# A change to a kernel

A Trainium2 kernel in raw Bass. Each change is traced through the code before it is run; then its result is given, and at the end why.

## The inputs

From the reference program:

~~~python
kernel_name = 'mk_prb_d1_jaxref_r8_616b84'
~~~

The reference program's inputs, by name, type and shape:

~~~text
L0_attn_x: float32 [4, 512, 128]
L0_attn_w_qkv: float32 [384, 128]
L0_attn_w_proj: float32 [128, 128]
L0_attn_b_proj: float32 [128]
L0_attn_rel_bias_table: float32 [32, 16]
L0_ffn_q_nw: float32 [255, 128]
L0_ffn_q_nb: float32 [255]
L0_ffn_q_w1: float32 [256, 128, 16]
L0_ffn_q_b1: float32 [256, 16]
L0_ffn_q_w2: float32 [256, 16, 128]
L0_ffn_q_b2: float32 [256, 128]
L0_ffn_k_nw: float32 [255, 128]
L0_ffn_k_nb: float32 [255]
L0_ffn_k_w1: float32 [256, 128, 16]
L0_ffn_k_b1: float32 [256, 16]
L0_ffn_k_w2: float32 [256, 16, 128]
L0_ffn_k_b2: float32 [256, 128]
L0_ffn_v_nw: float32 [255, 128]
L0_ffn_v_nb: float32 [255]
L0_ffn_v_w1: float32 [256, 128, 16]
L0_ffn_v_b1: float32 [256, 16]
L0_ffn_v_w2: float32 [256, 16, 128]
L0_ffn_v_b2: float32 [256, 128]
L0_ffn_f_nw: float32 [255, 128]
L0_ffn_f_nb: float32 [255]
L0_ffn_f_w1: float32 [256, 128, 16]
L0_ffn_f_b1: float32 [256, 16]
L0_ffn_f_w2: float32 [256, 16, 128]
L0_ffn_f_b2: float32 [256, 128]
~~~

## The kernel

This version passes the check below. Parts that the changes do not touch are left out, as marked.

~~~python
from contextlib import ExitStack
import concourse.bass as bass
from concourse import mybir
F32 = mybir.dt.float32
F32R = mybir.dt.float32r
BF16 = mybir.dt.bfloat16
I32 = mybir.dt.int32
ALU = mybir.AluOpType
ACT = mybir.ActivationFunctionType
X = mybir.AxisListType.X
P = 128
NB, NS = 4, 512
KT = NS // P
NT = NB * KT
H, D = 16, 8
HG = 4
HR = P // HG
NG = H // HG
BUCKETS = 32
SAT = 92
WIN = P + 2 * SAT
STRIP = 2 * NS - P
LEAVES, LW, NODES = 256, 16, 256
LB = P // LW
BLK = LEAVES // LB
TILES = NT + BLK
GT = 4
LOGIT_BANKS = (2, 3, 4, 5, 6, 7, 0, 1)
GROUPS = TILES // GT
NTREE = 3
TF = 3
ROW = P + 1
WROW = 2 * P + 1
U = HG * KT
LAG = 4
SLOTS = U + LAG
EARLY = 2
WEIGH_AT = 6
EPS_LN, EPS_SD = 1e-5, 1e-5
LOWEST = -3.0e38
C_ID, C_LQ, C_LK, C_HEAD, C_ONE, C_LEAF, C_B8, C_T, C_REV, C_N = 0, 128, 129, 130, 134, 138, 139, 171, 172, 300
CREDIT = {"ks": 1, "km": 1, "max": 2, "acc": 1, "osb": 1, "pv": 8, "p2": 17, "ot": 1, "pr": 1, "at": 1, "ex": 2,
          "yl": 1, "hr": 1, "hh": 1, "hm": 1, "mk": 1, "yy": 1, "st": 16}
STEPS = NB * NG
STAGE_AT = {"x": 0, "h": 2, "m": 3, "y": 5}
EVERY = 4
QK_FROM, ATT_FROM, ROUTE_FROM, F_FROM = 150, 167, 209, 252
ATT_PE, ATT_DVE, ATT_ACT = {"s": 0, "p": 2, "o": 4}, {"s": 0, "o": 4}, {"s": 1, "p": 2}
def slot_of(n, at):
    return n * SLOTS + at
def stages(slot_):
    found = []
    for what, d in STAGE_AT.items():
        for first, start, count in ((0, 0, NTREE * GROUPS), (NTREE * GROUPS, F_FROM, GROUPS)):
            k, rest = divmod(slot_ - start - d, EVERY)
            if rest == 0 and 0 <= k < count:
                found.append((what, first + k))
    return found
def qk_at(slot_):
    t, rest = divmod(slot_ - QK_FROM, 2)
    return [t] if rest == 0 and 0 <= t < 2 * NB else []
def attend(delays, slot_):
    return [(k, i) for i in range(NT) for k, d in reversed(delays.items()) if ATT_FROM + 5 * i // 2 + d == slot_]
def window(kt):
    return max(0, P * kt - SAT), min(NS, P * kt + P + SAT)
def backward(a):
    (step, n), (one, cols) = a.ap
    return bass.AP(tensor=a.tensor, offset=a.offset + one * (cols - 1), ap=[[step, n], [-one, cols]])
def build(nc, x, wq, wk, wv, wp, bp, table, onehot, cf, cb, nw, nb, wl, b2, out):
    bias_hi = nc.dram_tensor("bias_hi", [H, 2 * NS], F32).ap()
    bias_lo = nc.dram_tensor("bias_lo", [H, 2 * NS], F32).ap()
    bias_bf = nc.dram_tensor("bias_bf", [H, 2 * NS], BF16).ap()
    xs = [nc.dram_tensor(f"xs{t}", [TILES * P, ROW], F32).ap() for t in range(2)]
    ys = [nc.dram_tensor(f"ys{t}", [TILES * P, P], F32).ap() for t in range(NTREE)]
    ctx = ExitStack()
    with ctx:
        def sb(name, shape, dt=F32):
            return ctx.enter_context(nc.sbuf_tensor(name, shape, dt))
        xnT = sb("xnT", [P, NB * NS])
        u_hi = sb("u_hi", [P, H, WIN], F32R)
        u_lo = sb("u_lo", [P, H, WIN], F32R)
        strip = sb("strip", [P, H, STRIP], BF16)
        qs = sb("qs", [P, 2, NS], F32R)
        km = sb("km", [P, 2, HG, NS], F32R)
        ks = sb("ks", [P, NS])
        pt = sb("pt", [P, 2, HG, NS])
        osb = sb("osb", [P, NS])
        v_all = sb("v_all", [P, NT, P])
        v_aug = sb("v_aug", [P, 2, KT, HG, HR])
        b_pT = sb("b_pT", [P, NS])
        mx = sb("mx", [P, KT, P])
        att = sb("att", [P, KT, P])
        attT = sb("attT", [P, NS])
        acc = sb("acc", [P, NT, P])
        wq_s = sb("wq_s", [P, NG, P])
        wk_s = sb("wk_s", [P, NG, P])
        wv_s = sb("wv_s", [P, P])
        wp_s = sb("wp_s", [P, P])
        rc = sb("rc", [P, KT, HG])
        far = sb("far", [P, 2, H])
# ... lines 101 to 141 left out
        ps = ctx.enter_context(nc.psum_tensor("ps", [P, 8, NS], F32))
        OB, WB = 4, 6
        BB = {"x": 5, "h": 5, "m": 7, "y": 7}
        FB = (BB["x"], BB["m"])
        VB = LOGIT_BANKS[0:4]
        PJ = (1, 0)
        bank = lambda i: ps[:, i, :]
        S = {n: ctx.enter_context(nc.semaphore(n)) for n in (
            "d_ew0 d_ew1 d_ew2 d_ew3 d_x d_c d_w d_u d_b d_f d_z d_n d_sc z_mx pl tab_in d_far aug lkc mxc "
            "sl tick rt_in rt_out ones ln_m ln_r ln_sub ln_sq ln_out xT_ps xT_sb xnT_sb tab_ps tab_sb v_ps v_sb lg bit oh5 rk rt id wsc "
            "proj p1 mt p2 pv ot at pr h ex osb ats vr qs ks km max qs2 rc norm acc "
            "lx0 lx1 lw0 lw1 st xT xTs hh hr mk hm yy yl d_nf yT_ps yT_sb "
            "g_y g_b g_o0 g_o1 g_o2 g_o3 t_ps t_sb s_ps s_mx s_ex pT_ps pT_sb o_ps y_sb y_add dv d_out").split()}
        LX, LW_ = (S["lx0"], S["lx1"]), (S["lw0"], S["lw1"])
        block = ctx.enter_context(nc.Block())
        @block.sync
        def _(sp):
            for n, k in CREDIT.items():
                sp.sem_inc(S[n], k)
            sp.dma_start(acc[:], x.rearrange("b (t p) c -> p (b t) c", p=P)).then_inc(S["d_x"], 16)
            sp.dma_start(cst[:], cf).then_inc(S["d_c"], 16)
            sp.dma_start(cbt[:], cb).then_inc(S["d_c"], 16)
# ... lines 164 to 191 left out
            def rows(n):
                t, m = divmod(n, GROUPS)
                sp.dma_start(xl[:, n % 2], xs[t % 2][m * GT * P:(m + 1) * GT * P, :].rearrange("(t p) c -> p t c", p=P)
                             ).then_inc(LX[n % 2], 16)
            def blocks(n):
                return [sp.value_load(ew[0:1, n * GT + k:n * GT + k + 1], min_val=0, max_val=4 * BLK - 1) for k in range(GT)]
            def weights(block_of, par):
                for k, e in enumerate(block_of):
                    sp.dma_start(wt[:, par, k, :], wl[bass.ds(e, 1), :, :].rearrange("a p c -> p (a c)")).then_inc(LW_[par], 16)
            def turn(n, last):
                if n + 2 < last:
                    t = (n + 2) // GROUPS
                    if (n + 2) % GROUPS == 0:
                        sp.wait_ge(S[f"d_ew{t}"], 16)
                        sp.wait_ge(S["d_sc"], 16 * NT * (t + 1))
# ... lines 207 to 210 left out
                    weights(block_of, n % 2)
                t, m = divmod(n, GROUPS)
                sp.wait_ge(S["yl"], n + 1 + CREDIT["yl"])
                sp.dma_start(ys[t % NTREE][m * GT * P:(m + 1) * GT * P, :].rearrange("(t p) c -> p t c", p=P), yl[:]
# ... lines 215 to 217 left out
            for n in range(2):
                rows(n)
                weights(blocks(n), n)
            for n in range(NTREE * GROUPS):
                turn(n, NTREE * GROUPS)
            sp.wait_ge(S["s_ex"], KT)
            sp.dma_start(nw_f, nw[:, TF, :]).then_inc(S["d_nf"], 16)
# ... lines 225 to 229 left out
            sp.wait_ge(S["y_sb"], NT)
            for n in range(NTREE * GROUPS, NTREE * GROUPS + 2):
                weights(blocks(n), n % 2)
            sp.wait_ge(S["d_sc"], 16 * NT * (TF + 1))
            for n in range(NTREE * GROUPS, NTREE * GROUPS + 2):
                rows(n)
            for n in range(NTREE * GROUPS, (NTREE + 1) * GROUPS):
                turn(n, (NTREE + 1) * GROUPS)
            for b in range(NB):
                sp.wait_ge(S["y_add"], b + 1)
                sp.wait_ge(S["acc"], b + 1 + CREDIT["acc"])
                sp.dma_start(out[b].rearrange("(t p) c -> p t c", p=P), acc[:, b * KT:(b + 1) * KT, :]).then_inc(S["d_out"], 16)
            sp.wait_ge(S["d_out"], 16 * NB)
        @block.gpsimd
        def _(pool):
            pool.memset(flat(mx[:]), 0.0).then_inc(S["z_mx"], 1)
            pool.memset(xr[:, :, P:ROW], 0.0).then_inc(S["ones"], 1)
            pool.memset(v_aug[:].rearrange("p a b c d -> p (a b c d)"), 1.0).then_inc(S["ones"], 1)
            done = [0]
            def settle(ins):
                done[0] += 1
                ins.then_inc(S["pl"], 1)
                pool.wait_ge(S["pl"], done[0])
            G = nc.gpsimd
            def far_rows():
                pool.wait_ge(S["d_far"], 32)
                pool.wait_ge(S["d_f"], 48)
                G.tensor_tensor(tab_s, tab_s, far[0:BUCKETS, 0, :], ALU.subtract).then_inc(S["tab_in"], 1)
                settle(G.tensor_tensor(fc[:, 0], far[:, 1, :], far[:, 0, :], ALU.subtract))
# ... lines 259 to 264 left out
                for k in range(3):
                    last = G.tensor_copy(fc[HR * k:HR * k + HR, 0], fb[HR * k:HR * k + HR, k])
                    settle(last)
                pool.wait_ge(S["d_c"], 32)
                ident_jr = cst[:, C_ID:C_ID + P].rearrange("p (j r) -> p j r", r=HR)
                settle(G.tensor_tensor(rowm[:], ident_jr[:, 0], ident_jr[:, 1], ALU.add))
# ... lines 271 to 285 left out
                settle(G.memset(kr[96:97, :], 1.0))
                pool.sem_inc(S["aug"], 1)
            def left_rows():
                settle(G.memset(left[:].rearrange("p a b -> p (a b)"), -1.0))
                settle(G.affine_select(left[:], left[:], [[-P, KT], [P, KT - 1]], ALU.is_ge, 0.0,
                                       base=P - SAT - 1, channel_multiplier=-1))
                pool.wait_ge(S["d_z"], 32)
                for k in range(2 * HG):
                    c = HR * (k // 2) + 25 + 3 * (k % 2)
                    G.tensor_copy(mx[:, :, c:c + 3], left[:]).then_inc(S["mxc"], 1)
            def scatter(t):
                pool.wait_ge(S["sl"], t + 1)
                if t >= 2:
                    pool.wait_ge(S["mk"], GROUPS * (t - 1) + CREDIT["mk"])
                for k in range(NT):
                    pool.indirect_dma_start(out=xs[t % 2][:, :], out_offset=bass.IndirectOffsetOnAxis(ap=slot[:, t, k:k + 1], axis=0),
                                            in_=xr[:, k, :], in_offset=None).then_inc(S["d_sc"], 16)
                pool.wait_ge(S["d_sc"], 16 * NT * (t + 1))
            def fetch(dst, src, idx, op, done):
                pool.indirect_dma_start(out=dst, out_offset=None, in_=src[:, :],
                                        in_offset=bass.IndirectOffsetOnAxis(ap=idx, axis=0), compute_op=op).then_inc(done, 16)
            def gather_b2(t):
                for k in range(NT):
                    fetch(yt[:, t, k, :], b2, leaf[:, t, k:k + 1], ALU.bypass, S["g_b"])
            def gather(t):
                pool.wait_ge(S["g_b"], 16 * NT * (t + 1))
                pool.wait_ge(S["st"], 16 * GROUPS * (t + 1) + CREDIT["st"])
                for k in range(NT):
                    fetch(yt[:, t, k, :], ys[t], slot[:, t, k:k + 1], ALU.add, S["g_y"])
                pool.wait_ge(S["g_y"], 16 * NT * (t + 1))
            far_rows()
            pool.wait_ge(S["d_w"], 16 * 5)
            pool.wait_ge(S["ln_sub"], 1)
            pool.wait_ge(S["ln_sq"], 1)
            nc.gpsimd.tensor_tensor(acc[:], acc[:], bpb.unsqueeze(1).to_broadcast([P, NT, P]), ALU.add).then_inc(S["wsc"], 1)
            left_rows()
            scatter(0)
            scatter(1)
            pool.wait_ge(S["id"], NTREE)
            gather_b2(0)
            gather_b2(1)
            scatter(2)
            gather_b2(2)
            for t in range(NTREE):
                gather(t)
            scatter(TF)
            for k in range(NT):
                fetch(xr[:, k, 0:P], b2, leaf[:, TF, k:k + 1], ALU.add, S["g_b"])
            pool.wait_ge(S["g_b"], 16 * NT * (TF + 1))
            pool.wait_ge(S["st"], 16 * GROUPS * (NTREE + 1) + CREDIT["st"])
            for k in range(NT):
                fetch(xr[:, k, 0:P], ys[0], slot[:, TF, k:k + 1], ALU.add, S[f"g_o{k // KT}"])
            for b in range(NB):
                pool.wait_ge(S[f"g_o{b}"], 16 * KT)
                if b < NB - 1:
                    pool.wait_ge(S["acc"], b + 1 + CREDIT["acc"])
                part = slice(b * KT, (b + 1) * KT)
                G.tensor_tensor(acc[:, part], acc[:, part], xr[:, part, 0:P], ALU.add).then_inc(S["y_add"], 1)
        @block.vector
        def _(dve):
            V = nc.vector
            count = [0]
            def then(ins):
                count[0] += 1
                ins.then_inc(S["dv"], 1)
                dve.wait_ge(S["dv"], count[0])
            col = lambda c, n=1: cst[:, c:c + n]
            lg_bank = lambda k: bank(k).rearrange("p (t n) -> p t n", n=NODES)
            HT = NT // 2
            def norm(src, k, diff):
                for half in (slice(0, HT), slice(HT, NT)):
                    then(V.tensor_reduce(st[:, k, half], src[:, half, :], X, ALU.add))
                    then(V.tensor_scalar(st[:, k, half], st[:, k, half], -1.0 / P, None, ALU.mult))
                    dve.sem_inc(S["ln_m"], 1)
                V.tensor_tensor(diff, src, st[:, k, :].unsqueeze(2).to_broadcast([P, NT, P]), ALU.add).then_inc(S["ln_sub"], 1)
                if k == 2:
                    table_low()
                dve.wait_ge(S["ln_sq"], k // 2 + 1)
            rev = ps[0:H, WB - 1:WB + 1, :]
            two = lambda a: a.rearrange("p (a b) -> p a b", a=2)
            def table_high():
                dve.wait_ge(S["tab_ps"], 1)
                V.tensor_copy(two(f_hi), rev).then_inc(S["tab_sb"], 1)
            def table_low():
                dve.wait_ge(S["tab_sb"], 1)
                V.tensor_tensor(two(f_lo), rev, two(f_hi).bitcast(F32), ALU.subtract).then_inc(S["tab_sb"], 1)
                V.tensor_copy(two(f_bf), rev).then_inc(S["tab_sb"], 1)
            def inverse_root(k, nth):
                v, r, e = st[:, k, :], st[:, 6, :], st[:, 7, :]
                dve.wait_ge(S["rt_in"], nth)
                dve.wait_ge(S["rt_out"], nth)
                then(V.reciprocal(r, st[:, 5, :]))
                then(V.tensor_tensor(e, r, r, ALU.mult))
                then(V.tensor_tensor(e, e, v, ALU.mult))
                then(V.tensor_scalar(e, e, -0.5, 1.5, ALU.mult, ALU.add))
                then(V.tensor_tensor(v, r, e, ALU.mult))
            dve.wait_ge(S["d_x"], 16)
            norm(acc[:], 0, tok(t1))
            V.tensor_scalar(st[:, 1, :], st[:, 1, :], 1.0 / P, EPS_LN, ALU.mult, ALU.add).then_inc(S["rt_in"], 1)
            inverse_root(1, 1)
            dve.sem_inc(S["ln_r"], 1)
            dve.wait_ge(S["ln_sub"], 1)
            V.tensor_tensor(tok(t1)[:, 0:HT], tok(t1)[:, 0:HT], st[:, 1, 0:HT].unsqueeze(2).to_broadcast([P, HT, P]), ALU.mult
                            ).then_inc(S["ln_out"], 1)
            table_high()
            dve.wait_ge(S["ln_out"], 2)
            norm(tok(t1), 2, tok(t3))
            V.tensor_scalar(st[:, 3, :], st[:, 3, :], 1.0 / (P - 1), None, ALU.mult).then_inc(S["rt_in"], 1)
            dve.wait_ge(S["rt_out"], 2)
# ... lines 395 to 467 left out
                dve.wait_ge(S["rt"], t + 1)
                yield
                then(V.tensor_tensor(rows, rows, here, ALU.mult))
                then(V.tensor_reduce(st[:, 5, :], rows, X, ALU.add))
                V.tensor_copy(slot[:, t, :], st[:, 5, :])
                if t:
                    dve.wait_ge(S["d_sc"], 16 * NT * t)
                V.tensor_copy(xr[:, :, P], whole[:, 0:NT]).then_inc(S["sl"], 1)
                then(V.tensor_scalar(c(2), c(3), col(C_T), None, ALU.is_le))
                then(V.tensor_reduce(sm[:, 4, 0:1], c(2), X, ALU.add))
                then(V.tensor_scalar(ewc[:, t:t + 1], sm[:, 4, 0:1], float(BLK - 1), float(BLK * t), ALU.min, ALU.add))
                dve.sem_inc(S["id"], 1)
            bits_a = yt[:, 2].rearrange("p a b -> p (a b)").bitcast(BF16).rearrange("p (t n) -> p t n", n=NODES)
            dve.wait_ge(S["d_n"], 32)
            nbs = nodes[:, NTREE * NODES:2 * NTREE * NODES]
            then(V.tensor_scalar(nbs, nbs, -1.0, None, ALU.mult))
            for t in range(NTREE):
                for _ in route(t, nbs[:, t * NODES:(t + 1) * NODES], bits_a, t1, [(k, k) for k in LOGIT_BANKS], (0, 1)):
                    pass
            def split_q(n, par):
                dve.wait_ge(S["h"], 2 * n + 2)
                V.scalar_tensor_tensor(qs[:, par], qs[:, par].bitcast(F32), col(C_LQ), bank(PJ[0]), ALU.mult, ALU.add
                                       ).then_inc(S["qs"], 1)
            def split_k(n, par):
                dve.wait_ge(S["h"], 2 * n + 1)
                dve.wait_ge(S["km"], HG * n + 1)
                V.scalar_tensor_tensor(ks[:], ks[:], lkc[:, 0:1], bank(PJ[1]), ALU.mult, ALU.add).then_inc(S["ks"], 1)
                dve.wait_ge(S["ks"], n + 1 + CREDIT["ks"])
                for j in range(HG):
                    V.tensor_scalar(km[:, par, j], ks[:], hmask[:, j:j + 1], None, ALU.mult).then_inc(S["km"], 1)
            def row_max(n, g, u, banks=2):
                qt, j = divmod(u, HG)
                dve.wait_ge(S["p1"], U * n + u + 1)
                dve.sem_inc(S["tick"], 1)
                b0 = P * qt
                V.tensor_tensor_reduce(out=bank(u % banks), in0=bank(u % banks), in1=strip[:, HG * g + j, b0:b0 + NS],
                                       scale=1.0, scalar=LOWEST, op0=ALU.add, op1=ALU.max,
                                       accum_out=mx[:, qt, HR * j + 24:HR * j + 25]).then_inc(S["max"], 1)
            def sub_max(n, par):
                dve.wait_ge(S["mt"], n + 1)
                V.tensor_tensor(qs[:, par], qs[:, par].bitcast(F32), bank(WB), ALU.subtract).then_inc(S["qs2"], 1)
            def normalise(n, b, g):
                dve.wait_ge(S["ot"], n + 1 + CREDIT["ot"])
                if g == 0:
                    dve.wait_ge(S["at"], b + CREDIT["at"])
                o = bank(WB).rearrange("p (t j r) -> p t j r", t=KT, r=HR)
                V.reciprocal(rc[:], o[:, :, :, D]).then_inc(S["rc"], 1)
                dve.wait_ge(S["rc"], n + 1)
                a = att[:, :, g * HG * D:(g + 1) * HG * D].rearrange("p t (j d) -> p t j d", d=D)
                V.tensor_tensor(a, o[:, :, :, 0:D], rc[:].unsqueeze(3).to_broadcast([P, KT, HG, D]), ALU.mult
                                ).then_inc(S["norm"], 1)
            def add_out(b):
                dve.wait_ge(S["pr"], b + 1 + CREDIT["pr"])
                if b == NB - 1:
                    dve.wait_ge(S["y_add"], NB)
                a = acc[:, b * KT:(b + 1) * KT, :]
                V.tensor_tensor(a, a, bank(WB).rearrange("p (t c) -> p t c", c=P), ALU.add).then_inc(S["acc"], 1)
            def stage(k, n):
                if k == "m":
                    dve.wait_ge(S["mk"], n + 1 + CREDIT["mk"])
                    dve.wait_ge(S["hr"], n + 1 + CREDIT["hr"])
                    dve.wait_ge(S["yy"], n + CREDIT["yy"])
                    V.scalar_tensor_tensor(flat(hm[:]), bank(BB[k]), col(C_LEAF), flat(hr[:]), ALU.is_equal, ALU.mult
                                           ).then_inc(S["hm"], 1)
                elif k == "y":
                    dve.wait_ge(S["yy"], n + 1 + CREDIT["yy"])
                    dve.wait_ge(S["st"], 16 * n + CREDIT["st"])
                    V.tensor_copy(flat(yl[:]), bank(BB[k])).then_inc(S["yl"], 1)
            def route_y():
                for k in range(4):
                    dve.wait_ge(S["yT_ps"], k + 1)
                    V.tensor_copy(yT[:, k * NS:(k + 1) * NS], bank(FB[k % 2])).then_inc(S["yT_sb"], 1)
                    if k % 2:
                        yield
                dve.wait_ge(S["d_nf"], 32)
                then(V.tensor_scalar(nb_f, nb_f, -1.0, None, ALU.mult))
                yield
                yield from route(TF, nb_f, bits_f.bitcast(BF16)[:, 0:NT * NODES].rearrange("p (t n) -> p t n", n=NODES), work_f,
                                 [(k, FB[k % 2]) for k in range(8)], FB)
            def attention(k, i):
                if k == "s":
                    dve.wait_ge(S["s_ps"], i + 1)
                    V.tensor_reduce(st[:, 6, i:i + 1], bank(BB["x"]), X, ALU.max, negate=True).then_inc(S["s_mx"], 1)
                else:
                    dve.wait_ge(S["o_ps"], i + 1)
                    then(V.reciprocal(st[:, 7, i:i + 1], st[:, 5, i:i + 1]))
                    V.scalar_tensor_tensor(xr[:, i, 0:P], ps[:, BB["m"], 0:P], st[:, 7, i:i + 1], xr[:, i, 0:P],
                                           ALU.mult, ALU.add).then_inc(S["y_sb"], 1)
            route_f = route_y()
            def step(n):
                b, g = divmod(n, NG)
                par = g % 2
                nxt = n + 1 < STEPS
                if g > 0:
                    sub_max(n, par)
                if nxt and g > 0:
                    split_k(n + 1, 1 - par)
                    split_q(n + 1, 1 - par)
                for at in range(SLOTS):
                    if at == 2 and g > 0:
                        normalise(n - 1, b, g - 1)
                    if at >= LAG and nxt:
                        row_max(n + 1, (g + 1) % NG, at - LAG)
                    for k, i in stages(slot_of(n, at)):
                        stage(k, i)
                    for k, i in attend(ATT_DVE, slot_of(n, at)):
                        attention(k, i)
                    if slot_of(n, at) >= ROUTE_FROM:
                        next(route_f, None)
                if g == NG - 1:
                    if nxt:
                        sub_max(n + 1, 1 - par)
                    normalise(n, b, g)
                    if n + 2 < STEPS:
                        split_k(n + 2, par)
                        split_q(n + 2, par)
                    add_out(b)
            dve.wait_ge(S["d_u"], 48)
            dve.wait_ge(S["lkc"], 1)
            split_k(0, 0)
            split_q(0, 0)
            dve.wait_ge(S["d_z"], 32)
            for u in range(U):
                row_max(0, 0, u, 4)
            sub_max(0, 0)
            split_k(1, 1)
            split_q(1, 1)
            for n in range(STEPS):
                step(n)
        @block.scalar
        def _(act):
            A = nc.scalar
            def root(nth, k):
                act.wait_ge(S["rt_in"], nth)
                A.activation(st[:, 5, :], st[:, k, :], ACT.Sqrt).then_inc(S["rt_out"], 1)
            for k, (src, diff, dst) in enumerate(((acc, tok(t1), tok(t1)), (tok(t1), tok(t3), xr))):
                for i in range(NT):
                    if i % (NT // 2) == 0:
                        act.wait_ge(S["ln_m"], 2 * k + i // (NT // 2) + 1)
                    last = A.activation(tok(t2)[:, i], src[:, i], ACT.Square, bias=st[:, 2 * k, i:i + 1],
                                        accum_out=st[:, 2 * k + 1, i:i + 1])
                last.then_inc(S["ln_sq"], 1)
                if k == 0:
                    root(1, 1)
                else:
                    root(2, 3)
                    root(3, 3)
                act.wait_ge(S["ln_r"], k + 1)
                act.wait_ge(S["ln_sub"], k + 1)
                for i in range(NT // 2, NT):
                    last = A.activation(dst[:, i, 0:P], diff[:, i], ACT.Copy, scale=st[:, 2 * k + 1, i:i + 1])
                last.then_inc(S["ln_out"], 1)
            for k in range(4):
                act.wait_ge(S["xT_ps"], 4 + k + 1)
                A.activation(xn2T[:, k * NS:(k + 1) * NS], bank(4 + k), ACT.Copy).then_inc(S["xT_sb"], 1)
            def tile_blocks(t):
                act.wait_ge(S["id"], t + 1)
                act.dma_start(ew[0:1, t * TILES:(t + 1) * TILES], ewc[0:TILES, t:t + 1]).then_inc(S[f"d_ew{t}"], 16)
            for t in range(NTREE):
                if t == NTREE - 1:
                    for k in range(4):
                        act.wait_ge(S["v_ps"], k + 1)
                        A.activation(flat(v_all[:, 4 * k:4 * k + 4, :]), bank(VB[k]), ACT.Copy).then_inc(S["v_sb"], 1)
                tile_blocks(t)
            def high(n, which, par):
                act.wait_ge(S["proj"], 2 * n + 2 - which)
                if which == 0:
                    act.wait_ge(S["p2"], U * n + 1)
                    A.activation(qs[:, par], bank(PJ[0]), ACT.Copy).then_inc(S["h"], 1)
                else:
                    act.wait_ge(S["km"], HG * n + 1)
                    A.activation(ks[:].bitcast(F32R), bank(PJ[1]), ACT.Copy).then_inc(S["h"], 1)
            def values(n, b, g, par):
                act.wait_ge(S["pv"], KT * n + 4)
                A.activation(v_aug[:, par, :, :, 0:D],
                             v_all[:, b * KT:(b + 1) * KT, g * HG * D:(g + 1) * HG * D].rearrange("p t (j d) -> p t j d", d=D),
                             ACT.Copy).then_inc(S["vr"], 1)
            def exps(n, g, u):
                kt, j = divmod(u, HG)
                act.wait_ge(S["p2"], U * n + u + 1 + CREDIT["p2"])
                act.wait_ge(S["pv"], KT * n + kt - 1 + CREDIT["pv"])
                A.activation(pt[:, kt % 2, j, :], bank(2 + u % 2), ACT.Exp).then_inc(S["ex"], 1)
            def stage(k, n, par):
                if k == "x":
                    act.wait_ge(S["xT"], n + 1)
                    act.wait_ge(S["hh"], n + CREDIT["hh"])
                    A.activation(flat(xTs[:]), bank(BB[k]), ACT.Copy).then_inc(S["xTs"], 1)
                elif k == "h":
                    act.wait_ge(S["hh"], n + 1 + CREDIT["hh"])
                    act.wait_ge(S["hm"], n + CREDIT["hm"])
                    for i in range(GT):
                        last = A.activation(hr[:, i, :], ps[:, BB[k], i * P:(i + 1) * P],
                                            ACT.Relu if n < NTREE * GROUPS else ACT.Gelu, bias=wt[:, par, i, 2 * P:WROW])
                    last.then_inc(S["hr"], 1)
            def qk_out(t):
                act.wait_ge(S["t_ps"], t + 1)
                if t == 2 * NB - 2:
                    act.wait_ge(S["st"], 16 * NTREE * GROUPS + CREDIT["st"])
                b_ = t // 2
                A.activation(kT[:, b_ * NS:(b_ + 1) * NS] if t % 2 else qT[b_], bank(BB["xm"[t % 2]]), ACT.Copy,
                             scale=1.0 if t % 2 else float(P) ** -0.5).then_inc(S["t_sb"], 1)
            def attention(k, i):
                if k == "s":
                    act.wait_ge(S["s_mx"], i + 1)
                    if i >= 2:
                        act.wait_ge(S["pT_ps"], i - 1)
                    A.activation(b_ex[i % 2], bank(BB["x"]), ACT.Exp, bias=st[:, 6, i:i + 1], accum_out=st[:, 5, i:i + 1]
                                 ).then_inc(S["s_ex"], 1)
                else:
                    act.wait_ge(S["pT_ps"], i + 1)
                    if i >= 1:
                        act.wait_ge(S["o_ps"], i)
                    A.activation(b_pT[:], bank(BB["m"]), ACT.Copy).then_inc(S["pT_sb"], 1)
            def step(n):
                b, g = divmod(n, NG)
                nxt = n + 1 < STEPS
                if nxt and g > 0:
                    high(n + 1, 1, 1 - g % 2)
                for at in range(SLOTS):
                    if (EARLY - 1 if g == 0 else 0) <= at < U:
                        exps(n, g, at)
                    if at == 0 and nxt and g > 0:
                        high(n + 1, 0, 1 - g % 2)
                    if at == 10 and nxt:
                        values(n + 1, (n + 1) // NG, (n + 1) % NG, (g + 1) % 2)
                    for k, i in stages(slot_of(n, at)):
                        stage(k, i, i % 2)
                    for k, i in attend(ATT_ACT, slot_of(n, at)):
                        attention(k, i)
                    for t in qk_at(slot_of(n, at)):
                        qk_out(t)
                act.wait_ge(S["pv"], KT * n + KT + CREDIT["pv"])
                act.wait_ge(S["ot"], n + CREDIT["ot"])
                A.activation(osb[:], bank(OB), ACT.Copy).then_inc(S["osb"], 1)
                if g == NG - 1:
                    if n + 2 < STEPS:
                        high(n + 2, 1, 1)
                        high(n + 2, 0, 1)
                    if nxt:
                        for u in range(EARLY - 1):
                            exps(n + 1, 0, u)
                    act.wait_ge(S["at"], b + 1 + CREDIT["at"])
                    act.wait_ge(S["pr"], b + CREDIT["pr"])
                    A.activation(attT[:], bank(WB), ACT.Copy).then_inc(S["ats"], 1)
            act.wait_ge(S["ones"], 2)
            act.wait_ge(S["d_b"], 48)
            high(0, 1, 0)
            high(0, 0, 0)
            values(0, 0, 0, 0)
            act.wait_ge(S["wsc"], 3)
            high(1, 1, 1)
            high(1, 0, 1)
            for u in range(EARLY - 1):
                exps(0, 0, u)
            for n in range(STEPS):
                step(n)
        @block.tensor
        def _(pe):
            T = nc.tensor
            ident = cst[:, C_ID:C_ID + P]
            quarter = lambda b_, k: ps[:, b_, k * P:(k + 1) * P]
            pe.wait_ge(S["tab_in"], 1)
            for i, t in enumerate((xTs, hr)):
                b_ = WB - 1 + i
                last = T.matmul(ps[0:H, b_, :], tab_s, flat(t[0:BUCKETS]), start=True, stop=True)
            last.then_inc(S["tab_ps"], 1)
            pe.wait_ge(S["d_c"], 32)
            def transposes(src, b0, done):
                for k in range(4):
                    for i in range(4):
                        last = T.transpose(quarter(b0 + k, i), src(4 * k + i), ident)
                    last.then_inc(S[done], 1)
            pe.wait_ge(S["ln_out"], 2)
            transposes(lambda i: tok(t1)[:, i, :], 0, "xT_ps")
            pe.wait_ge(S["tab_sb"], 3)
            pe.wait_ge(S["ln_out"], 4)
            transposes(lambda i: xr[:, i, 0:P], 4, "xT_ps")
            def logits(src, w, banks=LOGIT_BANKS):
                for k in banks:
                    for i in range(2):
                        last = T.matmul(ps[:, k, i * NODES:(i + 1) * NODES], src[:, (2 * k + i) * P:(2 * k + i + 1) * P], w,
                                        start=True, stop=True)
                    last.then_inc(S["lg"], 1)
            def ranks(t, work, rank):
                wb = work.bitcast(BF16)
                o = wb[:, 30 * NT:62 * NT].rearrange("p (t n) -> p t n", n=BLK)
                tri, ones = cbt[:, 0], cbt[:, 1]
                pe.wait_ge(S["oh5"], t + 1)
                T.matmul(bank(rank[0]), tri, wb[:, 30 * NT:62 * NT], start=True, stop=False)
                for i in range(NT - 1):
                    T.matmul(ps[:, rank[0], (i + 1) * BLK:], ones, o[:, i:i + 1, :].to_broadcast([P, NT - 1 - i, BLK]),
                             start=False, stop=i == NT - 2)
                for i in range(NT):
                    last = T.matmul(ps[:, rank[1], 0:BLK], ones, o[:, i, :], start=i == 0, stop=i == NT - 1)
                last.then_inc(S["rk"], 1)
            pe.wait_ge(S["xnT_sb"], 4)
            pe.wait_ge(S["xT_sb"], 4)
            pe.wait_ge(S["d_n"], 32)
            nws = [nodes[:, t * NODES:(t + 1) * NODES] for t in range(NTREE)]
            logits(xn2T, nws[0])
            for t in range(NTREE):
                if t + 1 < NTREE:
                    pe.wait_ge(S["bit"], 8 * t + 8)
                    logits(xn2T, nws[t + 1], LOGIT_BANKS[0:4])
                ranks(t, t1, (0, 1))
                if t + 1 < NTREE:
                    logits(xn2T, nws[t + 1], LOGIT_BANKS[4:6])
                    pe.wait_ge(S["rt"], t + 1)
                    logits(xn2T, nws[t + 1], LOGIT_BANKS[6:8])
            pe.wait_ge(S["d_w"], 16 * 5)
# ... lines 778 to 782 left out
            def project(n, b, g, which):
                last = T.matmul(bank(PJ[which]), (wq_s, wk_s)[which][:, g, :], xnT[:, b * NS:(b + 1) * NS],
                                start=True, stop=which == 0)
                if which:
                    last = T.matmul(bank(PJ[1]), kl[:, g, :], kr[:], start=False, stop=True)
                last.then_inc(S["proj"], 1)
            def scores_q(n, u, par, banks=2):
                qt, j = divmod(u, HG)
                if u == 0:
                    pe.wait_ge(S["qs"], n + 1)
                if u < HG:
                    pe.wait_ge(S["km"], HG * n + j + 1 + CREDIT["km"])
                if banks == 2:
                    pe.wait_ge(S["max"], U * n + u - 1 + CREDIT["max"])
                elif u >= banks:
                    pe.wait_ge(S["max"], u + 1 - banks + CREDIT["max"])
                T.matmul(bank(u % banks), qs[:, par, qt * P:(qt + 1) * P], backward(km[:, par, j, :]), start=True, stop=True
                         ).then_inc(S["p1"], 1)
            def scores_k(n, g, u, par):
                kt, j = divmod(u, HG)
                if u == 0:
                    pe.wait_ge(S["qs2"], n + 1)
                pe.wait_ge(S["ex"], U * n + u - 1 + CREDIT["ex"])
                lo, hi = window(kt)
                u0 = lo - P * kt + SAT
                T.matmul(bank(2 + u % 2), km[:, par, j, kt * P:(kt + 1) * P], qs[:, par, :], start=True, stop=False)
                for half, stop in ((u_hi, False), (u_lo, True)):
                    last = T.matmul(ps[:, 2 + u % 2, lo:hi], rev_r[:], half[:, HG * g + j, u0:u0 + hi - lo], start=False, stop=stop)
                last.then_inc(S["p2"], 1)
            def weigh(n, kt, par):
                pe.wait_ge(S["ex"], U * n + HG * kt + HG + CREDIT["ex"])
                if kt == 0:
                    pe.wait_ge(S["vr"], n + 1)
                    pe.wait_ge(S["osb"], n + CREDIT["osb"])
                for j in range(HG):
                    last = T.matmul(ps[HR * j:HR * j + HR, OB, :], v_aug[:, par, kt, j, :], pt[:, kt % 2, j, :],
                                    start=kt == 0, stop=kt == KT - 1)
                last.then_inc(S["pv"], 1)
            def max_rows(n):
# ... lines 822 to 825 left out
                elif g == 1:
                    pe.wait_ge(S["qs2"], n)
                    pe.wait_ge(S["acc"], b + CREDIT["acc"])
                else:
                    pe.wait_ge(S["norm"], n - 1)
# ... lines 831 to 833 left out
            def tokens_first(n):
                pe.wait_ge(S["osb"], n + 1 + CREDIT["osb"])
                if n + 1 < STEPS:
                    pe.wait_ge(S["qs2"], n + 2)
                else:
                    pe.wait_ge(S["norm"], n)
                for k in range(KT):
                    last = T.transpose(quarter(WB, k), osb[:, k * P:(k + 1) * P], ident)
                last.then_inc(S["ot"], 1)
            def output(b, following):
                pe.wait_ge(S["norm"], b * NG + NG)
                for k in range(KT):
                    last = T.transpose(quarter(WB, k), att[:, k, :], ident)
                last.then_inc(S["at"], 1)
                if following is not None:
                    scores_k(following, 0, EARLY - 1, 0)
                pe.wait_ge(S["ats"], b + 1)
                for k in range(KT):
                    last = T.matmul(quarter(WB, k), attT[:, k * P:(k + 1) * P], wp_s[:], start=True, stop=True)
                last.then_inc(S["pr"], 1)
            def stage(k, n, par):
                half = n // 2
                if k == "x":
                    pe.wait_ge(LX[par], half * 16 + 16)
                    pe.wait_ge(S["hr"], n + CREDIT["hr"])
                    for i in range(GT):
                        last = T.transpose(quarter(BB[k], i), xl[:, par, i, 0:P], ident)
                    last.then_inc(S["xT"], 1)
                elif k == "h":
                    pe.wait_ge(LW_[par], half * (16 * GT) + 16 * GT)
                    pe.wait_ge(S["xTs"], n + 1)
                    for i in range(GT):
                        last = T.matmul(quarter(BB[k], i), wt[:, par, i, 0:P], xTs[:, i, :], start=True, stop=True)
                    last.then_inc(S["hh"], 1)
                elif k == "m":
                    pe.wait_ge(S["yl"], n + CREDIT["yl"])
                    for i in range(GT):
                        last = T.transpose(quarter(BB[k], i), xl[:, par, i, P:ROW].to_broadcast([P, P]), ident)
                    last.then_inc(S["mk"], 1)
                else:
                    pe.wait_ge(S["hm"], n + 1 + CREDIT["hm"])
                    for i in range(GT):
                        last = T.matmul(quarter(BB[k], i), hm[:, i, :], wt[:, par, i, P:2 * P], start=True, stop=True)
                    last.then_inc(S["yy"], 1)
            def qk_in(t):
                if t == 0:
                    pe.wait_ge(S["hr"], NTREE * GROUPS + CREDIT["hr"])
                    pe.wait_ge(S["g_y"], 16 * NT * 2)
                elif t == 1:
                    pe.wait_ge(S["yl"], NTREE * GROUPS + CREDIT["yl"])
                else:
                    pe.wait_ge(S["t_sb"], t - 1)
                for i in range(KT):
                    last = T.transpose(quarter(BB["xm"[t % 2]], i), yt[:, t % 2, t // 2 * KT + i, :], ident)
                last.then_inc(S["t_ps"], 1)
            def y_transposed(k):
                if k < 2:
                    pe.wait_ge(S["y_sb"], NT)
                else:
                    pe.wait_ge(S["yT_sb"], k - 1)
                for i in range(4):
                    last = T.transpose(quarter(FB[k % 2], i), xr[:, 4 * k + i, 0:P], ident)
                last.then_inc(S["yT_ps"], 1)
            def y_logits(k):
                if k < 2:
                    pe.wait_ge(S["yT_sb"], 4)
                    pe.wait_ge(S["d_nf"], 32)
                else:
                    pe.wait_ge(S["bit"], 8 * TF + k - 1)
                for i in range(2):
                    last = T.matmul(ps[:, FB[k % 2], i * NODES:(i + 1) * NODES], yT[:, (2 * k + i) * P:(2 * k + i + 1) * P],
                                    nw_f, start=True, stop=True)
                last.then_inc(S["lg"], 1)
            def attention(k, i):
                b_, c = divmod(i, KT)
                if k == "s":
                    if i == 0:
                        pe.wait_ge(S["t_sb"], 2 * NB)
                    else:
                        pe.wait_ge(S["s_ex"], i)
# ... lines 914 to 930 left out
            def route_y(after):
                for k in {0: (0, 1), 1: (2, 3)}.get(after, ()):
                    y_transposed(k)
                for k in {3: (0, 1), 4: (2,), 5: (3,), 6: (4,), 7: (5,), 8: (6,), 9: (7,)}.get(after, ()):
                    y_logits(k)
                if after == 14:
                    ranks(TF, work_f, FB)
            def step(n):
                b, g = divmod(n, NG)
                par = g % 2
                nxt = n + 1 < STEPS
                if g > 0:
                    max_rows(n)
                    if nxt:
                        project(n + 1, (n + 1) // NG, (n + 1) % NG, 1)
                for at in range(SLOTS):
                    if (EARLY if g == 0 else 0) <= at < U:
                        scores_k(n, g, at, par)
                    if at == 0 and nxt and g > 0:
                        project(n + 1, (n + 1) // NG, (n + 1) % NG, 0)
                    if at == 2 and g > 0:
                        tokens_first(n - 1)
                    if at >= LAG and nxt:
                        scores_q(n + 1, at - LAG, 1 - par)
                    if at >= WEIGH_AT and (at - WEIGH_AT) % HG == 0:
                        weigh(n, (at - WEIGH_AT) // HG, par)
                    for k, i in stages(slot_of(n, at)):
                        stage(k, i, i % 2)
                    for t in qk_at(slot_of(n, at)):
                        qk_in(t)
                    for k, i in attend(ATT_PE, slot_of(n, at)):
                        attention(k, i)
                    route_y(slot_of(n, at) - ROUTE_FROM)
                if g == NG - 1:
                    if nxt:
                        max_rows(n + 1)
                    if n + 2 < STEPS:
                        project(n + 2, b + 1, 1, 1)
                        project(n + 2, b + 1, 1, 0)
                    tokens_first(n)
                    if nxt:
                        for u in range(EARLY - 1):
                            scores_k(n + 1, 0, u, 0)
                    output(b, n + 1 if nxt else None)
            pe.wait_ge(S["wsc"], 3)
            pe.wait_ge(S["aug"], 1)
            pe.wait_ge(S["rt"], NTREE)
            project(0, 0, 0, 1)
            project(0, 0, 0, 0)
            for u in range(U):
                scores_q(0, u, 0, 4)
            max_rows(0)
            project(1, 0, 1, 1)
            project(1, 0, 1, 0)
            pe.wait_ge(S["d_u"], 48)
            for u in range(EARLY):
                scores_k(0, 0, u, 0)
            for n in range(STEPS):
                step(n)
def bucket_of(distance):
    import numpy as np
    edges = np.array([1, 2, 3, 4, 5, 6, 7, 8, 12, 16, 23, 32, 46, 64, 91])
    return (distance > 0) * (BUCKETS // 2) + np.searchsorted(edges, np.abs(distance), side="right")
def constants():
    import numpy as np
    p = np.arange(P)
    c = np.zeros((P, C_N), np.float32)
    c[:, C_ID:C_ID + P] = np.eye(P)
    c[:, C_LQ] = -((p % HR >= 2 * D) & (p % HR < 3 * D)).astype(np.float32)
    c[:, C_LK] = -((p % HR >= D) & (p % HR < 2 * D)).astype(np.float32)
    for j in range(HG):
        c[:, C_HEAD + j] = (p // HR == j) & (p % HR < 3 * D)
        c[:, C_ONE + j] = p == HR * j + 3 * D
    c[:, C_LEAF] = p // LW
    c[:, C_B8:C_B8 + BLK] = LB * np.arange(BLK)
    c[:, C_T] = P * p
    c[:, C_REV:C_REV + P] = np.eye(P)[::-1]
    tri = np.stack([(p[:, None] < p[None, :]).astype(np.float32), np.ones((P, P), np.float32)], axis=1)
    d = np.arange(2 * NS)
    onehot = bucket_of(NS - 1 - d)[None, :] == np.arange(BUCKETS)[:, None]
    return c, tri, onehot.astype(np.float32)
def kernel(**inp):
    import ml_dtypes
    import numpy as np
    import concourse.bacc as bacc
    from concourse.bass_utils import run_bass_kernel_spmd
    a = {k: np.asarray(v) for k, v in inp.items()}
    c, tri, onehot = constants()
    w = a["L0_attn_w_qkv"]
    def spread(w_part, parts):
        o = np.zeros((P, NG, HG, HR), np.float32)
        v = w_part.T.reshape(P, NG, HG, D)
        for k in range(parts):
            o[:, :, :, k * D:(k + 1) * D] = v
        return o.reshape(P, NG, P)
    trees = "qkvf"
    get = lambda t, n: a[f"L0_ffn_{t}_{n}"]
    nw = np.zeros((P, 4, NODES), np.float32)
    nb = np.zeros((4, NODES), np.float32)
    wl = np.zeros((4, BLK, P, WROW), np.float32)
    b2 = np.zeros((4 * LEAVES, P), np.float32)
    for i, t in enumerate(trees):
        nw[:, i, :NODES - 1] = get(t, "nw").T
        nb[i, :NODES - 1] = get(t, "nb")
        wl[i, :, :, 0:P] = get(t, "w1").reshape(BLK, LB, P, LW).transpose(0, 2, 1, 3).reshape(BLK, P, P)
        wl[i, :, :, P:2 * P] = get(t, "w2").reshape(BLK, P, P)
        wl[i, :, :, 2 * P] = get(t, "b1").reshape(BLK, P)
        b2[i * LEAVES:(i + 1) * LEAVES] = get(t, "b2")
    arrays = {
        "x": a["L0_attn_x"], "wq": spread(w[0:P], 3), "wk": spread(w[P:2 * P], 3),
        "wv": np.ascontiguousarray(w[2 * P:].T), "wp": np.ascontiguousarray(a["L0_attn_w_proj"].T),
        "bp": a["L0_attn_b_proj"], "table": a["L0_attn_rel_bias_table"], "onehot": onehot, "cf": c,
        "cb": tri.astype(ml_dtypes.bfloat16), "nw": nw, "nb": nb, "wl": wl.reshape(4 * BLK, P, WROW), "b2": b2,
    }
    nc = bacc.Bacc("TRN2", target_bir_lowering=False, num_devices=1)
    args = [nc.dram_tensor(f"in_{k}", v.shape, mybir.dt.from_np(v.dtype), kind="ExternalInput").ap() for k, v in arrays.items()]
    out = nc.dram_tensor("out", (NB, NS, P), F32, kind="ExternalOutput").ap()
# ... lines 1048 to 1051 left out
~~~

## The check

Each version is built for the chip and then run in the instruction-level simulator with its race detector on. The run must end, and the outputs must be finite and agree with the reference within bounds. A version can fail by a data race, a semaphore race, a deadlock, NaN or inf, wrong values, a read of memory that it has not written, or a refusal by the build. The simulator fills memory that was never written with NaN and refuses most reads of bytes that still belong to an earlier tile.

## Change 1, to the kernel above

~~~diff
--- before.py
+++ after.py
@@ -44,7 +44,7 @@
 STEPS = NB * NG
 STAGE_AT = {"x": 0, "h": 2, "m": 3, "y": 5}
 EVERY = 4
-QK_FROM, ATT_FROM, ROUTE_FROM, F_FROM = 150, 167, 209, 252
+QK_FROM, ATT_FROM, ROUTE_FROM, F_FROM = 150, 167, 209, 322
 ATT_PE, ATT_DVE, ATT_ACT = {"s": 0, "p": 2, "o": 4}, {"s": 0, "o": 4}, {"s": 1, "p": 2}
 def slot_of(n, at):
     return n * SLOTS + at
@@ -594,6 +594,9 @@
             split_q(1, 1)
             for n in range(STEPS):
                 step(n)
+            for at in range(STEPS * SLOTS, F_FROM + GROUPS * EVERY + EVERY):
+                for k, i in stages(at):
+                    stage(k, i)
         @block.scalar
         def _(act):
             A = nc.scalar
@@ -721,6 +724,9 @@
                 exps(0, 0, u)
             for n in range(STEPS):
                 step(n)
+            for at in range(STEPS * SLOTS, F_FROM + GROUPS * EVERY + EVERY):
+                for k, i in stages(at):
+                    stage(k, i, i % 2)
         @block.tensor
         def _(pe):
             T = nc.tensor
@@ -987,6 +993,9 @@
                 scores_k(0, 0, u, 0)
             for n in range(STEPS):
                 step(n)
+            for at in range(STEPS * SLOTS, F_FROM + GROUPS * EVERY + EVERY):
+                for k, i in stages(at):
+                    stage(k, i, i % 2)
 def bucket_of(distance):
     import numpy as np
     edges = np.array([1, 2, 3, 4, 5, 6, 7, 8, 12, 16, 23, 32, 46, 64, 91])
~~~

### Trace

1. The diff, in order.
- Hunk 1: `F_FROM` goes from 252 to 322. It feeds `stages()`, so the slots for groups 36 to 47 move. They use PSUM banks 5 and 7, buffers xl, wt, xTs, hr, hm, yl, and semaphores xT, xTs, hh, hr, mk, hm, yy, yl.
- Hunk 2: a tail loop on DVE after `step(n)` calls `stage(k, i)`, covering kinds "m" and "y".
- Hunk 3: the same on ACT with `stage(k, i, i % 2)`, covering "x" and "h".
- Hunk 4: the same on PE, covering all four kinds.

2. Constants: KT = 4, NT = 16, NG = 4, STEPS = 16, U = 16, SLOTS = 20, so the steps cover slots 0 to 319. LB = 8, BLK = 32, TILES = 48, GROUPS = 12, NTREE * GROUPS = 36. The tail range is range(320, 322 + 48 + 4), slots 320 to 373.

3. Does the tail cover every moved stage? Group 36 (k = 0): x at 322, h 324, m 325, y 327. Group 41 (k = 5): x 342, y 347. Group 47 (k = 11): x 366, h 368, m 369, y 371. All lie in 320..373, and none at or below 319. Before the change x began at 252 and the last y fell at 301, inside step 15 (slots 300 to 319). Each group still runs exactly once on each engine; coverage closes.

4. Does the first range in `stages` fire again in the tail? It allows k < 36, so its last y is at 4*35 + 5 = 145. No duplicates.

5. Names in the tail: `stage` and `stages` are in scope in each engine function, and the loop variable is `at`. The parity `i % 2` matches the call in `step`. No new operand shape appears. This closes.

6. Does anything inside `step` depend on the moved stages? In DVE `step(n)`, when g == NG - 1, `add_out(b)` is the last call. For n = 15, b = 3 it runs `if b == NB - 1: dve.wait_ge(S["y_add"], NB)`, that is y_add >= 4. y_add has no entry in CREDIT, so it starts at 0. The new DVE loop stands after all of `for n in range(STEPS): step(n)`, hence after this wait.

7. Who raises y_add? Only GpSimd's closing loop, `G.tensor_tensor(acc[:, part], ...).then_inc(S["y_add"], 1)`. Before it GpSimd runs `pool.wait_ge(S["st"], 16 * GROUPS * (NTREE + 1) + CREDIT["st"])`, which is 16*12*4 + 16 = 784, and only then issues the fetches counted by g_o0 to g_o3.

8. Can st reach 784 early? The store to `ys` in `turn(n, last)` is preceded by `sp.wait_ge(S["yl"], n + 1 + CREDIT["yl"])`. For n = 36 that is yl >= 38. The trees 0 to 2 give yl = 1 + 36 = 37. The 38th comes from `V.tensor_copy(flat(yl[:]), bank(BB[k])).then_inc(S["yl"], 1)` in DVE's stage "y" for group 36, now at slot 327. The increment on the store is in a left-out part of `turn`, but DVE's own "y" wait on `16 * n + CREDIT["st"]` and the 784 fix it at 16 a group. After 36 stores st is 16 + 576 = 592, short of 784 by 192, twelve groups.

9. The ring: DVE `add_out(3)` waits for y_add; y_add needs GpSimd past st >= 784; st needs SP's stores of groups 36 to 47; SP needs yl >= 38; yl needs DVE's tail, behind `add_out(3)` on the same queue. The Trainium skill page "TensorE: Matmul & The Clock Gate" gives VectorE's queue as strict FIFO, so the tail cannot slip past. In the old order y of group 47 was at slot 301, ahead of `add_out(3)`, so the ring was open.

10. How far do the others get? PE and ACT do not wait on `acc` after step 15: `output(3, None)` waits on norm and ats, both supplied ahead of DVE's block. They enter the tail and run x and h of group 36. PE's m for group 36 needs yl >= 37, met; its y needs hm >= 36 + 1 + CREDIT = 38, while DVE left 37. PE stops there.

11. Is a race met before the stop? Banks 5 and 7 are used by `route_y` from slot 209 on. PE's `ranks(TF, ...)` at slot 223 writes them, and DVE's consuming lines in `route` are left out. Group 36 x additionally needs LX, which SP fills only after `d_sc` >= 16*16*4, after `scatter(TF)` waits on sl. Moving the stages later takes no wait away from them here. Bank 6 is separate from both. Nothing printed opens a race.

12. Weighed: coverage, names and banks close. The cycle DVE, GpSimd, SP, DVE is certain on every schedule, since each wait lacks any other source. The forecast is a deadlock at `add_out(3)`.

Verdict before the run: it deadlocks (chance of passing: 2 in 100).

### Result

The version deadlocked.

~~~text
DeadlockException: Deadlock detected!
simulate(): machine quiescent with 22 timeline(s) still parked — deadlock:
  Core 0: PE waits for DVE, DVE waits for PL, PL waits for SP, SP waits for PE.
  Core 0: PE is stuck at I-10873 (Matmult, kernel.py:882): hm (Sem175) is 37 and must be >= 38. DVE I-5580 (TensorScalarPtr, kernel.py:530) would add 1, but comes 2 instructions after I-5576, where DVE is stuck; 11 more instructions would add to it.
  Core 0: DVE is stuck at I-5576 (TensorTensor, kernel.py:524): y_add (Sem196) is 0 and must be >= 4. PL I-3723 (TensorTensor, kernel.py:343) would add 1, but comes 33 instructions after I-3674, where PL is stuck; 3 more instructions would add to it.
  Core 0: PL is stuck at I-3674 (RegisterMove, just before kernel.py:305): st (Sem169) is 592 and must be >= 784. SP I-2476 (DMACopy, kernel.py:214) would add 16, but comes 8 instructions after I-11437, where SP is stuck; 11 more instructions would add to it.
  Core 0: SP is stuck at I-11437 (FusedRegOps, just before kernel.py:200): yy (Sem176) is 37 and must be >= 38. PE I-10876 
~~~

## Trying a fix

Step 9 found this ring. The message matches it: DVE awaits `y_add` 0 of 4, PL `st` 592 of 784, SP `yy` 37 of 38, and PE `hm` 37 of 38, which the DVE tail raises. The message is cut after SP's line.

~~~diff
--- before.py
+++ after.py
@@ -582,5 +582,6 @@
                         split_k(n + 2, par)
                         split_q(n + 2, par)
-                    add_out(b)
+                    if b < NB - 1:
+                        add_out(b)
             dve.wait_ge(S["d_u"], 48)
             dve.wait_ge(S["lkc"], 1)
@@ -598,4 +599,5 @@
                 for k, i in stages(at):
                     stage(k, i)
+            add_out(NB - 1)
         @block.scalar
         def _(act):
~~~

DVE now runs groups 36 to 47 before it waits for `y_add` 4, so `st` can reach 784. Nothing in the tail waits for the last `acc` increment, and GpSimd's last addition does not either. Bank 6 keeps the projection untouched, since the tail uses banks 5 and 7. All counts stay. The left-out lines of `turn` and `route` carry a small risk of a hidden second fault. Chance of passing: 91 in 100.

The patched version passed the check.

The run confirms that moving `add_out(NB - 1)` behind the DVE tail ends the deadlock; no race or wrong value showed, and the patched version was not run on a chip. This cures the fault: the stages that feed `y_add` now precede the wait for it. Change 1 stays whole, and no wait is dropped or added. Batch 3's projection add comes after the tail, but it needed those stages anyway. Calling the tail inside the last `step`, before `add_out(b)`, would give the same order.

## Why change 1 failed

The rule that decides the case is in-order issue on VectorE, which the Trainium skill page "TensorE: Matmul & The Clock Gate" gives as strict FIFO: work placed after a wait cannot supply what that wait needs. Before the change the last y stage fell at slot 252 + 44 + 5 = 301, ahead of `add_out(3)`. A chip would likely hang too, since the skill page "Debugging Trainium Hangs" names unsatisfiable waits as a cause.

The trace in hindsight. The forecast of the trace was right, and steps 6 to 9 decided it.

Step 9's "SP needs yl >= 38" is a true need, but it is not where SP stops. The message parks SP on yy, so step 12's "The cycle DVE, GpSimd, SP, DVE" leaves PE out: SP waits for PE, and PE for DVE. The sentence "Step 9 found this ring" before the fix therefore holds only for the links from DVE through GpSimd to SP; the message closes the ring through `yy` and `hm`, not through `yl`. SP's wait line is likely in the left-out part of `turn`. Step 10 had PE's own stop right.

Step 8 inferred 16 per store without the left-out increment; the message confirms it. Step 11 could judge races only by the printed lines, with the consuming lines in `route` left out; the patched version ran past the old stop with the race detector on and passed.

To carry over. When stages are moved past the end of an engine's main loop, check each wait that now stands ahead of them on that in-order queue, and follow its producers through the other engines to see whether they need the moved stages.
